# Start of the gated attention layer: first batch's row maxima moved to one PSUM bank pair, with batch 1's query and value projections, the turns and the query split interleaved among them

A Trainium2 kernel in raw Bass, reviewed for correctness before it was run.

## The reference

~~~python
import numpy as np
import jax
import jax.numpy as jnp
def _softmax(x, axis=-1):
    return jax.nn.softmax(x, axis=axis)
def _gelu(x):
    return jax.nn.gelu(x, approximate=True)
def _silu(x):
    return jax.nn.silu(x)
def _sigmoid(x):
    return jax.nn.sigmoid(x)
def _layernorm(x, axis=-1, eps=1e-05):
    m = jnp.mean(x, axis=axis, keepdims=True)
    v = jnp.var(x, axis=axis, keepdims=True)
    return (x - m) / jnp.sqrt(v + eps)
def _scatter_add(tgt, idx, src, axis=0):
    return tgt.at[idx].add(src)
def _segment_sum(src, seg, n):
    return jax.ops.segment_sum(src, seg, n)
kernel_name = 'mk_flamingo_gated_d2_seqx_r4_683667'
def setup_inputs(seed: int=0):
    np.random.seed(seed)
    _w = jnp.asarray
    def _rec_inputs():
        import jax
        import jax.numpy as jnp
        _rk = jax.random.key(seed)
        x = -0.000125 + 0.9999 * jax.random.normal(jax.random.fold_in(_rk, 1), (8, 256, 256), jnp.float32)
        _lenS = 256 - jax.random.randint(jax.random.fold_in(_rk, 7), (8,), 0, max(1, 256 // 4) + 1, jnp.int32)
        _lenS2 = 256 - jax.random.randint(jax.random.fold_in(_rk, 8), (8,), 0, max(1, 256 // 4) + 1, jnp.int32)
        _ctx_1024P = jax.random.normal(jax.random.fold_in(_rk, 11), (8, 16, 256), jnp.float32)
        _ctx_1024c = jax.random.dirichlet(jax.random.fold_in(_rk, 511), 0.3 * jnp.ones((16,), jnp.float32), (8, 256))
        _ctx_1024t = jnp.einsum('bsk,bkd->bsd', _ctx_1024c, _ctx_1024P)
        _ctx_1024t = _ctx_1024t * jax.lax.rsqrt(jnp.mean(jnp.square(_ctx_1024t)) + 1e-12) * 0.953939
        ctx_1024 = -1.52775e-05 + 0.999936 * (_ctx_1024t + 0.3 * jax.random.normal(jax.random.fold_in(_rk, 611), (8, 256, 256), jnp.float32))
        _g = jax.random.normal(jax.random.fold_in(_rk, 9001), (2, 2), jnp.float32)
        _g = jnp.sign(_g) * jnp.maximum(jnp.abs(_g), 1.0) + (_g == 0) * 1.0
        g_xattn = _g[0]
        g_ffn = _g[1]
        return (x, ctx_1024, g_xattn, g_ffn)
    x, ctx_1024, g_xattn, g_ffn = _rec_inputs()
    def _L0_xattn_setup():
        import jax, jax.numpy as jnp
        import numpy as np
        DECAY = 0.9
        key = jax.random.key(seed)
        k1, k2, k3 = jax.random.split(key, 3)
        B, S, D = (8, 1024, 256)
        q = jax.random.normal(k1, (B, S, D), dtype=jnp.float32)
        k = jax.random.normal(k2, (B, S, D), dtype=jnp.float32)
        v = jax.random.normal(k3, (B, S, D), dtype=jnp.float32)
        return {'q': q, 'k': k, 'v': v}
    _L0_xattn_all = _L0_xattn_setup()
    _L0_xattn_in = {k: v for k, v in _L0_xattn_all.items() if k in ()}
    del _L0_xattn_all
    def _L0_ffn_setup():
        import jax, jax.numpy as jnp
        import numpy as np
        E = 32
        H = 256
        I = 128
        G = 8
        TKG = 4
        TOPK = 8
        NSH = 2
        SCALE = 2.5
        key = jax.random.key(seed)
        ks = jax.random.split(key, 10)
        s = 0.02
        return {'hidden_states': jax.random.normal(ks[0], (2, 256, H), jnp.float32), 'gate_w': jax.random.normal(ks[1], (E, H), jnp.float32) * s, 'gate_bias': jax.random.normal(ks[2], (E,), jnp.float32) * s, 'w_gate': jax.random.normal(ks[3], (E, I, H), jnp.float32) * s, 'w_up': jax.random.normal(ks[4], (E, I, H), jnp.float32) * s, 'w_down': jax.random.normal(ks[5], (E, H, I), jnp.float32) * s, 'sh_gate': jax.random.normal(ks[6], (I * NSH, H), jnp.float32) * s, 'sh_up': jax.random.normal(ks[7], (I * NSH, H), jnp.float32) * s, 'sh_down': jax.random.normal(ks[8], (H, I * NSH), jnp.float32) * s}
    _L0_ffn_all = _L0_ffn_setup()
    _L0_ffn_in = {k: v for k, v in _L0_ffn_all.items() if k in ('gate_w', 'gate_bias', 'w_gate', 'w_up', 'w_down', 'sh_gate', 'sh_up', 'sh_down')}
    del _L0_ffn_all
    def _L1_xattn_setup():
        import jax, jax.numpy as jnp
        import numpy as np
        D_MODEL = 256
        N_HEADS = 16
        D_HEAD = D_MODEL // N_HEADS
        WINDOW = 128
        def _heads(x):
            B, S, _ = x.shape
            return x.reshape(B, S, N_HEADS, D_HEAD).transpose(0, 2, 1, 3)
        key = jax.random.key(seed)
        ks = jax.random.split(key, 11)
        B, S = (1, 1024)
        s = 1.0 / np.sqrt(D_MODEL)
        return {'query': jax.random.normal(ks[0], (B, S, D_MODEL), jnp.float32), 'key': jax.random.normal(ks[1], (B, S, D_MODEL), jnp.float32), 'value': jax.random.normal(ks[2], (B, S, D_MODEL), jnp.float32), 'Wq': jax.random.normal(ks[3], (D_MODEL, D_MODEL), jnp.float32) * s, 'bq': jnp.zeros((D_MODEL,), jnp.float32), 'Wk': jax.random.normal(ks[4], (D_MODEL, D_MODEL), jnp.float32) * s, 'bk': jnp.zeros((D_MODEL,), jnp.float32), 'Wv': jax.random.normal(ks[5], (D_MODEL, D_MODEL), jnp.float32) * s, 'bv': jnp.zeros((D_MODEL,), jnp.float32), 'Wo': jax.random.normal(ks[6], (D_MODEL, D_MODEL), jnp.float32) * s, 'bo': jnp.zeros((D_MODEL,), jnp.float32)}
    _L1_xattn_all = _L1_xattn_setup()
    _L1_xattn_in = {k: v for k, v in _L1_xattn_all.items() if k in ('Wq', 'bq', 'Wk', 'bk', 'Wv', 'bv', 'Wo', 'bo')}
    del _L1_xattn_all
    def _L1_ffn_setup():
        import jax, jax.numpy as jnp
        import numpy as np
        D_MODEL = 256
        HIDDEN = 1024
        N_ROUTING = 2
        key = jax.random.key(seed)
        ks = jax.random.split(key, 10)
        s = 0.02
        x = jax.random.normal(ks[0], (4, 1024, D_MODEL), dtype=jnp.float32)
        gate_w = jax.random.normal(ks[1], (N_ROUTING, D_MODEL), dtype=jnp.float32) * s
        w1 = jax.random.normal(ks[2], (N_ROUTING, D_MODEL, HIDDEN), dtype=jnp.float32) * s
        b1 = jax.random.normal(ks[3], (N_ROUTING, HIDDEN), dtype=jnp.float32) * s
        w2 = jax.random.normal(ks[4], (N_ROUTING, HIDDEN, D_MODEL), dtype=jnp.float32) * s
        b2 = jax.random.normal(ks[5], (N_ROUTING, D_MODEL), dtype=jnp.float32) * s
        sw1 = jax.random.normal(ks[6], (D_MODEL, HIDDEN), dtype=jnp.float32) * s
        sb1 = jax.random.normal(ks[7], (HIDDEN,), dtype=jnp.float32) * s
        sw2 = jax.random.normal(ks[8], (HIDDEN, D_MODEL), dtype=jnp.float32) * s
        sb2 = jax.random.normal(ks[9], (D_MODEL,), dtype=jnp.float32) * s
        return {'x': x, 'gate_w': gate_w, 'w1': w1, 'b1': b1, 'w2': w2, 'b2': b2, 'sw1': sw1, 'sb1': sb1, 'sw2': sw2, 'sb2': sb2}
    _L1_ffn_all = _L1_ffn_setup()
    _L1_ffn_in = {k: v for k, v in _L1_ffn_all.items() if k in ('gate_w', 'w1', 'b1', 'w2', 'b2', 'sw1', 'sb1', 'sw2', 'sb2')}
    del _L1_ffn_all
    return {'x': x, 'ctx_1024': ctx_1024, 'g_xattn': g_xattn, 'g_ffn': g_ffn, 'L0_ffn_gate_w': _L0_ffn_in['gate_w'], 'L0_ffn_gate_bias': _L0_ffn_in['gate_bias'], 'L0_ffn_w_gate': _L0_ffn_in['w_gate'], 'L0_ffn_w_up': _L0_ffn_in['w_up'], 'L0_ffn_w_down': _L0_ffn_in['w_down'], 'L0_ffn_sh_gate': _L0_ffn_in['sh_gate'], 'L0_ffn_sh_up': _L0_ffn_in['sh_up'], 'L0_ffn_sh_down': _L0_ffn_in['sh_down'], 'L1_xattn_Wq': _L1_xattn_in['Wq'], 'L1_xattn_bq': _L1_xattn_in['bq'], 'L1_xattn_Wk': _L1_xattn_in['Wk'], 'L1_xattn_bk': _L1_xattn_in['bk'], 'L1_xattn_Wv': _L1_xattn_in['Wv'], 'L1_xattn_bv': _L1_xattn_in['bv'], 'L1_xattn_Wo': _L1_xattn_in['Wo'], 'L1_xattn_bo': _L1_xattn_in['bo'], 'L1_ffn_gate_w': _L1_ffn_in['gate_w'], 'L1_ffn_w1': _L1_ffn_in['w1'], 'L1_ffn_b1': _L1_ffn_in['b1'], 'L1_ffn_w2': _L1_ffn_in['w2'], 'L1_ffn_b2': _L1_ffn_in['b2'], 'L1_ffn_sw1': _L1_ffn_in['sw1'], 'L1_ffn_sb1': _L1_ffn_in['sb1'], 'L1_ffn_sw2': _L1_ffn_in['sw2'], 'L1_ffn_sb2': _L1_ffn_in['sb2']}
def reference(x, ctx_1024, g_xattn, g_ffn, L0_ffn_gate_w, L0_ffn_gate_bias, L0_ffn_w_gate, L0_ffn_w_up, L0_ffn_w_down, L0_ffn_sh_gate, L0_ffn_sh_up, L0_ffn_sh_down, L1_xattn_Wq, L1_xattn_bq, L1_xattn_Wk, L1_xattn_bk, L1_xattn_Wv, L1_xattn_bv, L1_xattn_Wo, L1_xattn_bo, L1_ffn_gate_w, L1_ffn_w1, L1_ffn_b1, L1_ffn_w2, L1_ffn_b2, L1_ffn_sw1, L1_ffn_sb1, L1_ffn_sw2, L1_ffn_sb2):
    import jax
    import jax.numpy as jnp
    def _L0_xattn_ref(q, k, v):
        import jax, jax.numpy as jnp
        import numpy as np
        DECAY = 0.9
        kv = jnp.swapaxes(k * v, 0, 1)
        def step(r, kv_t):
            r = DECAY * r + kv_t
            return (r, r)
        r0 = jnp.zeros(q.shape[:1] + q.shape[2:], dtype=q.dtype)
        _, rs = jax.lax.scan(step, r0, kv)
        return q * jnp.swapaxes(rs, 0, 1)
    def _L0_ffn_ref(hidden_states, gate_w, gate_bias, w_gate, w_up, w_down, sh_gate, sh_up, sh_down):
        import jax, jax.numpy as jnp
        import numpy as np
        E = 32
        H = 256
        I = 128
        G = 8
        TKG = 4
        TOPK = 8
        NSH = 2
        SCALE = 2.5
        B, S, Hd = hidden_states.shape
        h = hidden_states.reshape(-1, Hd)
        logits = h.astype(jnp.float32) @ gate_w.T
        scores = jax.nn.sigmoid(logits)
        sc = scores + gate_bias
        grp = sc.reshape(-1, G, E // G)
        group_scores = jax.lax.top_k(grp, 2)[0].sum(-1)
        gidx = jax.lax.top_k(group_scores, TKG)[1]
        gmask = jnp.sum(jax.nn.one_hot(gidx, G, dtype=sc.dtype), axis=1)
        smask = jnp.repeat(gmask, E // G, axis=1)
        masked = jnp.where(smask > 0, sc, jnp.zeros_like(sc))
        tki = jax.lax.top_k(masked, TOPK)[1]
        tkw = jnp.take_along_axis(scores, tki, axis=1)
        tkw = tkw / (tkw.sum(-1, keepdims=True) + 1e-20)
        tkw = tkw * SCALE
        combine = (jax.nn.one_hot(tki, E, dtype=tkw.dtype) * tkw[..., None]).sum(1)
        g = jax.nn.silu(jnp.einsum('th,eih->tei', h, w_gate))
        u = jnp.einsum('th,eih->tei', h, w_up)
        routed = jnp.einsum('tei,ehi->th', g * u * combine[:, :, None], w_down)
        sg = jax.nn.silu(h @ sh_gate.T)
        shared = sg * (h @ sh_up.T) @ sh_down.T
        return (routed + shared).reshape(B, S, Hd)
    def _L1_xattn_ref(query, key, value, Wq, bq, Wk, bk, Wv, bv, Wo, bo):
        import jax, jax.numpy as jnp
        import numpy as np
        D_MODEL = 256
        N_HEADS = 16
        D_HEAD = D_MODEL // N_HEADS
        WINDOW = 128
        def _heads(x):
            B, S, _ = x.shape
            return x.reshape(B, S, N_HEADS, D_HEAD).transpose(0, 2, 1, 3)
        B, S, _ = query.shape
        q = _heads(query @ Wq.T + bq)
        k = _heads(key @ Wk.T + bk)
        v = _heads(value @ Wv.T + bv)
        scores = jnp.einsum('bhqd,bhkd->bhqk', q, k) / np.sqrt(D_HEAD).astype(np.float32)
        idx = jnp.arange(S)
        local = jnp.abs(idx[:, None] - idx[None, :]) <= WINDOW // 2
        scores = jnp.where(local[None, None, :, :], scores, -jnp.inf)
        attn = jax.nn.softmax(scores, axis=-1)
        ctx = jnp.einsum('bhqk,bhkd->bhqd', attn, v)
        ctx = ctx.transpose(0, 2, 1, 3).reshape(B, S, D_MODEL)
        return ctx @ Wo.T + bo
    def _L1_ffn_ref(x, gate_w, w1, b1, w2, b2, sw1, sb1, sw2, sb2):
        import jax, jax.numpy as jnp
        import numpy as np
        D_MODEL = 256
        HIDDEN = 1024
        N_ROUTING = 2
        B, S, D = x.shape
        xf = x.reshape(-1, D)
        gate_scores = xf @ gate_w.T
        gate_probs = jax.nn.softmax(gate_scores, axis=-1)
        top1 = jnp.argmax(gate_probs, axis=-1)
        one_hot = jax.nn.one_hot(top1, N_ROUTING, dtype=xf.dtype)
        masked = xf[None, :, :] * one_hot.T[:, :, None]
        h = jax.nn.relu(jnp.einsum('end,edh->enh', masked, w1) + b1[:, None, :])
        expert_out = jnp.einsum('enh,ehd->end', h, w2) + b2[:, None, :]
        routing_output = expert_out.sum(axis=0)
        shared = jax.nn.relu(xf @ sw1 + sb1) @ sw2 + sb2
        return (routing_output + shared).reshape(B, S, D)
    x = x + jnp.tanh(g_xattn[0]) * _L0_xattn_ref(_layernorm(x, axis=-1), ctx_1024, ctx_1024)
    x = x + jnp.tanh(g_ffn[0]) * _L0_ffn_ref(_layernorm(x, axis=-1), L0_ffn_gate_w, L0_ffn_gate_bias, L0_ffn_w_gate, L0_ffn_w_up, L0_ffn_w_down, L0_ffn_sh_gate, L0_ffn_sh_up, L0_ffn_sh_down)
    x = x + jnp.tanh(g_xattn[1]) * _L1_xattn_ref(_layernorm(x, axis=-1), ctx_1024, ctx_1024, L1_xattn_Wq, L1_xattn_bq, L1_xattn_Wk, L1_xattn_bk, L1_xattn_Wv, L1_xattn_bv, L1_xattn_Wo, L1_xattn_bo)
    x = x + jnp.tanh(g_ffn[1]) * _L1_ffn_ref(_layernorm(x, axis=-1), L1_ffn_gate_w, L1_ffn_w1, L1_ffn_b1, L1_ffn_w2, L1_ffn_b2, L1_ffn_sw1, L1_ffn_sb1, L1_ffn_sw2, L1_ffn_sb2)
    return x
_drawn_inputs = setup_inputs
def setup_inputs(seed=0):
    import zlib
    import numpy as np
    out = dict(_drawn_inputs(seed))
    spreads = {'g_ffn': (-1.0, 0.6),
     'L1_xattn_bq': (0.0, 2.0),
     'L1_xattn_bk': (0.0, 2.0),
     'L1_xattn_bv': (0.0, 0.8),
     'L1_xattn_bo': (0.0, 0.79)}
    factors = {'L0_ffn_gate_w': 8.0,
     'L0_ffn_gate_bias': 8.0,
     'L0_ffn_w_gate': 8.0,
     'L0_ffn_w_up': 8.0,
     'L0_ffn_w_down': 8.0,
     'L0_ffn_sh_gate': 8.0,
     'L0_ffn_sh_up': 8.0,
     'L0_ffn_sh_down': 8.0,
     'L1_ffn_gate_w': 6.243,
     'L1_ffn_w1': 5.347,
     'L1_ffn_b1': 8.0,
     'L1_ffn_w2': 4.314,
     'L1_ffn_b2': 33.09,
     'L1_ffn_sw1': 5.371,
     'L1_ffn_sb1': 22.791,
     'L1_ffn_sw2': 4.504,
     'L1_ffn_sb2': 42.595,
     'L1_xattn_Wq': 2.702}
    for name, (base, spread) in spreads.items():
        noise = np.random.default_rng([zlib.crc32(name.encode()), seed]).standard_normal(out[name].shape)
        drawn = base * np.exp(spread * noise) if base else spread * noise
        out[name] = jnp.asarray(drawn.astype(out[name].dtype))
    for name, factor in factors.items():
        out[name] = (out[name] * factor).astype(out[name].dtype)
    return out
~~~

## The kernel before

This version passed the check below.

Parts that the change does not touch are left out, as marked.

~~~python
from contextlib import ExitStack
import concourse.bass as bass
from concourse import mybir
F32 = mybir.dt.float32
F16 = mybir.dt.float16
BF16 = mybir.dt.bfloat16
ALU = mybir.AluOpType
ACT = mybir.ActivationFunctionType
AX = mybir.AxisListType
ds = bass.ds
P = 128
B, S, D = 8, 256, 256
TOK = B * S
NT = TOK // P
KC = D // P
CH = 512
NC = TOK // CH
CT = CH // P
E, INNER, GROUPS, TOP_GROUPS, TOP_K = 32, 128, 8, 4, 8
PER_GROUP = E // GROUPS
SHARED = 2
NE = E + SHARED
EW = 3 * D
HEADS, DH, WINDOW = 16, 16, 64
SPAN = P + WINDOW
HIDDEN, SOURCES = 1024, 3
BLOCKS = SOURCES * HIDDEN // P
QD = 2 * D
W1_COLS = BLOCKS * 2 * D
ATT_COLS = KC * (QD + QD + D + D)
REST = W1_COLS + ATT_COLS
PIECES = 16
PW = REST // PIECES
WS = 64.0
EPS = 1e-5
DECAY = 0.9
SCALE = 2.5
NEG = -1e30
R_G, R_BIAS = 0, 4
R_BV = R_BIAS + E
R_BO = R_BV + D
R_B2 = R_BO + D
ROWS = R_B2 + SOURCES * D
C_BQ, C_BK, C_B1 = 0, 4, 8
C_GW = C_B1 + BLOCKS
C_GD = C_GW + KC * E
COLS = C_GD + KC * 2
class Count:
    def __init__(self, engine, sem):
        self.engine, self.sem, self.at = engine, sem, 0
    def inc(self, ins):
        ins.then_inc(self.sem, 1)
        self.at = self.at + 1
        return ins
    def wait(self):
        self.engine.wait_ge(self.sem, self.at)
def since(engine, sem, count):
    if not isinstance(count, int) or count > 0:
        engine.wait_ge(sem, count)
def flat(t):
    return t[:, :, :].rearrange("p a n -> p (a n)")
def one(a):
    return a.rearrange("p a n -> p (a n)")
def two_layers(nc, x, ctx_in, ctxT_in, wexp, wrest, rows_in, cols_in, out):
    st = ExitStack()
    with st:
        def sb(name, shape, dt=F32):
            return st.enter_context(nc.sbuf_tensor(name, shape, dt))
        def sem(name):
            return st.enter_context(nc.semaphore(name))
        PAIRS = NE // 2
        UNITS = 2 * NC
        LAST = PAIRS - 1
        X = sb("X", [P, NT, D])
        TM = sb("TM", [P, NT, D])
# ... lines 76 to 93 left out
        shift = sb("shift", [P, NT])
        hT_hi = sb("hT_hi", [P, KC, TOK], F16)
        hT_lo = sb("hT_lo", [P, KC, TOK], F16)
        uT_hi = sb("uT_hi", [P, KC, TOK], F16)
        uT_lo = sb("uT_lo", [P, KC, TOK], F16)
# ... lines 99 to 133 left out
        PT = flat(TM)[:, 0:8 * 2 * SPAN].rearrange("p (n h q) -> p n h q", n=4, h=2)
        HV = DH + 1
# ... lines 136 to 151 left out
        A_Q = W1_COLS
        A_K = A_Q + KC * QD
        A_V = A_K + KC * QD
        A_O = A_V + KC * D
        s0_hi, s0_lo, s1_hi, s1_lo = (t[:, :, 0:CH] for t in (sT_hi, sT_lo, uT_hi, uT_lo))
        second_mask = sT_hi[:, 0, CH:2 * CH]
        ps = st.enter_context(nc.psum_tensor("ps", [P, 8, 512], F32))
# ... lines 159 to 184 left out
        bias_rows, bias_added, bias2_added = sem("bias_rows"), sem("bias_added"), sem("bias2_added")
        q_done, k_done, v_done = sem("q_done"), sem("k_done"), sem("v_done")
        tq_done, tk_done, qh_done, kh_done = sem("tq_done"), sem("tk_done"), sem("qh_done"), sem("kh_done")
        alone_zero, alone_loaded, v_hi_done = sem("alone_zero"), sem("alone_loaded"), sem("v_hi_done")
        q_ready, k_ready, v_ready = sem("q_ready"), sem("k_ready"), sem("v_ready")
        rows_done, max_done = sem("rows_done"), sem("max_done")
        nm_turned, nm_ready = sem("nm_turned"), sem("nm_ready")
        sT_done, exp_done, masked = sem("sT_done"), sem("exp_done"), sem("masked")
        p_hi_done, p_split, av_done, av_read = sem("p_hi_done"), sem("p_split"), sem("av_done"), sem("av_read")
        cx_ready, cx_turned, c_hi_done, c_split = sem("cx_ready"), sem("cx_turned"), sem("c_hi_done"), sem("c_split")
        o_done, x_added = sem("o_done"), sem("x_added")
        gd_ready, diff_done, mask_ready, sources_ready = \
            sem("gd_ready"), sem("diff_done"), sem("mask_ready"), sem("sources_ready")
        h_done, relu_done, h_hi_done, h_split = sem("h_done"), sem("relu_done"), sem("h_hi_done"), sem("h_split")
        d_done, y_added = sem("d_done"), sem("y_added")
        MASKED_AHEAD, SPLIT_AHEAD, D_AHEAD, Y_AHEAD = 1, 2, 4, 1
        LOOPED = (B - 4) // 2 * 2
        GATES_AFTER, FIRST_UNITS = (3, 5), (5, 7)
        TURN_ROWS, TURN, TURN_HI, TURN_LO = (6, 12), (8, 14), (9, 15), (10, 16)
        HALF = NT // 2
        EARLY = 4
        FFN_EARLY = 12
        def turn_bank(n):
            return n if n < 2 else 5 + (n - 2) % 3
        def later(i):
            return not isinstance(i, int) or i > 0
        def last_pair(i):
            return isinstance(i, int) and i == LAST
        def last_chunk(c):
            return isinstance(c, int) and c == NC - 1
        def within(b):
            return not isinstance(b, int) or b < B
        def rows_bank(b, n):
            return 2 if later(b) or n % 2 == 0 else 0
        block = st.enter_context(nc.Block())
        @block.sync
        def _(sp):
            sp.dma_start(rows[:, :], rows_in.broadcast_to([P, ROWS])).then_inc(rows_loaded, 16)
            for q in range(4):
                sp.dma_start(TM[:, 4 * q:4 * q + 4, :], ctx_in[:, 4 * q:4 * q + 4, :]).then_inc(ctx_loaded[q], 16)
                sp.dma_start(X[:, 4 * q:4 * q + 4, :], x[:, 4 * q:4 * q + 4, :]).then_inc(x_in[q], 16)
            sp.dma_start(cols[:, :], cols_in).then_inc(cols_loaded, 16)
            for k in range(2):
                sp.dma_start(ew_raw[:, k, :], wexp[k, :, :]).then_inc(ew_loaded[k], 16)
            sp.dma_start(pc_raw[:, :], wrest[:, 0:PW]).then_inc(pc_loaded, 16)
            sp.wait_ge(x_mixed, B)
            sp.dma_start(flat(TM), ctxT_in).then_inc(ctxT_loaded, 16)
            def next_experts(i):
                for k in range(2):
                    sp.wait_ge(ew_split[k], i + 1)
                    sp.dma_start(ew_raw[:, k, :], one(wexp[ds(2 * i + 2 + k, 1), :, :].rearrange("a p n -> p a n")))\
                        .then_inc(ew_loaded[k], 16)
            with sp.Fori(0, PIECES - 1) as i:
                next_experts(i)
                sp.wait_ge(pc_split, i + 1)
                sp.dma_start(pc_raw[:, :], wrest[:, ds((i + 1) * PW, PW)]).then_inc(pc_loaded, 16)
            next_experts(LAST - 1)
            def set_apart(b):
                sp.wait_ge(q_ready, b + 1)
                since(sp, exp_done, 8 * b)
                for j in range(4):
# ... lines 246 to 255 left out
        def _(pool):
# ... lines 257 to 322 left out
            def mask(b, n):
# ... lines 324 to 326 left out
                def cut(a, size, base, sign):
                    w = PT[:, n % 4, :, a:a + size]
                    return nc.gpsimd.affine_select(out=w, in_=w, pattern=[[0, 2], [-sign, size]], base=base,
                                                   channel_multiplier=sign, compare_op=ALU.is_ge, fill=0.0)
                cut(0, WINDOW, WINDOW, -1)
# ... lines 332 to 374 left out
        def _(act):
# ... lines 376 to 392 left out
            for b in range(B):
# ... lines 394 to 397 left out
                last.then_inc(mix_scaled, 1)
            def turn_hi(t, n, bank):
                act.wait_ge(t.turned, n + 1)
                nc.scalar.activation(hT_hi[:, :, ds(n * 2 * P, 2 * P)],
                                     ps[:, bank, :].rearrange("p (k n) -> p k n", k=KC), ACT.Copy)\
                    .then_inc(t.hi_done, 1)
# ... lines 404 to 455 left out
            def query_key(b, par):
                act.wait_ge(q_done, b + 1)
                since(act, q_ready, b)
                for g in range(4):
                    last = nc.scalar.activation(tq[:, g * D:g * D + D], ps[:, g // 2, (g % 2) * D:(g % 2) * D + D],
                                                ACT.Identity, bias=bq4[:, g:g + 1], scale=0.25 / WS)
                last.then_inc(tq_done, 1)
                act.wait_ge(tq_done, b + 1)
                nc.scalar.activation(qh, tq, ACT.Copy).then_inc(qh_done, 1)
                act.wait_ge(k_done, b + 1)
# ... lines 466 to 522 left out
        def _(dve):
# ... lines 524 to 612 left out
            nc.vector.scalar_tensor_tensor(gw_lo[:, :], cols[:, C_GW:C_GW + KC * E], WS, gw_hi[:, :], ALU.mult,
                                           ALU.subtract).then_inc(gw_split, 1)
            def turn_rows(t, n, at=None):
                if at is None:
                    since(dve, t.turned, n - 1)
# ... lines 618 to 622 left out
                last.then_inc(t.rows_ready, 1)
            def turn_lo(t, n, bank):
                dve.wait_ge(t.hi_done, n + 1)
                cut = ds(n * 2 * P, 2 * P)
                nc.vector.tensor_tensor(hT_lo[:, :, cut], ps[:, bank, :].rearrange("p (k n) -> p k n", k=KC),
                                        hT_hi[:, :, cut], ALU.subtract).then_inc(t.lo_done, 1)
            def weights_lo(k, n):
                dve.wait_ge(ew_hi_done[k], n + 1)
# ... lines 631 to 729 left out
            def add_down(i, u):
                dve.wait_ge(down_done, i * UNITS + u + 1)
                e = 2 * i + u // NC
                for t in range(CT):
                    tile = (u % NC) * CT + t
                    of = weight[:, e, tile:tile + 1] if isinstance(i, int) else weight[:, ds(e, 1), tile]
                    last = nc.vector.scalar_tensor_tensor(
                        X[:, tile, :], ps[:, 4 + 2 * (u % 2) + t // 2, (t % 2) * D:(t % 2) * D + D], of,
                        X[:, tile, :], ALU.mult, ALU.add)
                last.then_inc(added, 1)
            def chunk_stats(u):
                dve.wait_ge(added, LAST * UNITS + u + 1)
                for t in range(CT):
                    last = tile_stats((u % NC) * CT + t)
                return last
            def more_constants():
                step.inc(nc.vector.tensor_tensor(gd[:, :], cols[:, C_GD + 1:C_GD + 4:2], cols[:, C_GD:C_GD + 3:2],
# ... lines 747 to 765 left out
            def pair(i):
                for u in range(UNITS):
                    if not last_pair(i) or u < UNITS - 2:
                        gated(i * UNITS + u + 2, u + 2)
                    if last_pair(i) and u == UNITS - 2:
                        dve.wait_ge(rstd_ready, 5)
                        turn_rows(turns[1], 0)
                        turn_rows(turns[1], 1)
                    add_down(i, u)
                    if u == 0 and later(i):
                        weights_lo(1, i)
                    if not later(i) and u < 6:
                        router_parts[u]()
                    if u == 2 and later(i) and not last_pair(i):
                        piece_lo(i)
                    if u == 4 and not last_pair(i):
# ... lines 782 to 794 left out
            with dve.Fori(1, LAST) as i:
                pair(i)
            pair(LAST)
            chunk_stats(UNITS - 2)
            step.inc(chunk_stats(UNITS - 1))
            step.wait()
            moments(EARLY, NT)
            for par in range(2):
                nc.vector.memset(V2[par][:, :, DH], 1.0)
                last = nc.vector.memset(V2[par][:, :, DH + HV], 0.0)
            step.inc(last)
            step.wait()
            def split_queries(b):
                dve.wait_ge(qh_done, b + 1)
                since(dve, alone_loaded, 64 * b)
                nc.vector.scalar_tensor_tensor(qs, qh, slotm[:, 0:1], tq, ALU.mult, ALU.add).then_inc(q_ready, 1)
            def split_values(b, par):
                dve.wait_ge(v_done, b + 1)
                step.inc(nc.vector.scalar_tensor_tensor(
                    vt.rearrange("p (k n) -> p k n", k=2), ps[:, 4, :].rearrange("p (k n) -> p k n", k=2), 1.0 / WS,
                    rows[:, R_BV:R_BV + D].unsqueeze(1).broadcast_to([P, 2, D]), ALU.mult, ALU.add))
                step.wait()
                vh = vt.rearrange("p (n d) -> p n d", d=DH)
                nc.vector.tensor_copy(V2[par][:, :, 0:DH], vh).then_inc(v_hi_done, 1)
            def maxima(b, n):
                qt, gp, jp = n // 4, (n // 2) % 2, n % 2
                dve.wait_ge(rows_done, 8 * b + n + 1)
                a = rows_bank(b, n)
                o = nm[:, qt, gp * 8 + jp * 4:gp * 8 + jp * 4 + 4].rearrange("p (j g) -> p j g", j=2)
                nc.vector.tensor_reduce(o, ps[:, a:a + 2, 0:2 * SPAN].rearrange("p a (g q) -> p a g q", g=2),
                                        AX.X, ALU.max, negate=True).then_inc(max_done, 1)
            def context_lo(b):
                dve.wait_ge(c_hi_done, b + 1)
                nc.vector.tensor_tensor(cT_lo, ps[:, 5, :].rearrange("p (k n) -> p k n", k=KC), cT_hi,
                                        ALU.subtract).then_inc(c_split, 1)
            def add_attention(b):
                dve.wait_ge(o_done, b + 1)
                dve.wait_ge(bias_added, b + 1)
                xb = flat(X[:, ds(2 * b, 2), :])
                nc.vector.scalar_tensor_tensor(xb, ps[:, 4, :], tgw[:, 1:2], xb, ALU.mult, ALU.add)\
                    .then_inc(x_added, 1)
            def batch_stats(b):
                dve.wait_ge(x_added, b + 1)
                tile_stats(2 * b)
                return tile_stats(2 * b + 1)
            def half_context(b, half):
                dve.wait_ge(av_done, 8 * b + 4 * half + 4)
                for qt in range(2):
                    last = nc.vector.tensor_reduce(
                        avs[:, qt, :, :], ps[:, 6 + qt, 0:8 * 2 * HV].rearrange("p (h s d) -> p h d s", h=8, s=2),
                        AX.X, ALU.add)
                last.then_inc(av_read, 1)
                dve.wait_ge(av_read, 2 * b + half + 1)
                step.inc(nc.vector.reciprocal(rc[:, :, :], avs[:, :, :, DH]))
                step.wait()
# ... lines 850 to 861 left out
            def attend(b, par):
                for n in range(8):
# ... lines 864 to 867 left out
                    if within(b + 1):
                        maxima(b + 1, n)
                    if n == 2 and later(b):
                        context_lo(b - 1)
                    if n == 4 and later(b):
                        add_attention(b - 1)
                    if n == 3 and not within(b + 1):
                        moments(0, FFN_EARLY)
                    if n in (4, 5) and not within(b + 1):
                        dve.wait_ge(rstd_ready, 7)
                        since(dve, turns[2].turned, n - 4)
                        turn_rows(turns[2], n - 4, 0)
                    if n in (5, 6) and not within(b + 1):
                        turn_lo(turns[2], n - 5, 3)
                probabilities_lo(b, 6)
                if within(b + 1):
                    turn_maxima(b + 1)
                probabilities_lo(b, 7)
                if within(b + 2):
                    split_queries(b + 2)
                if later(b):
                    batch_stats(b - 1)
                half_context(b, 1)
                if within(b + 2):
                    split_values(b + 2, par)
            STEPS = 3
            def turn_two(n):
                turn_lo(turns[1], n, turn_bank(n))
                turn_lo(turns[1], n + 1, turn_bank(n + 1))
            split_queries(0)
            dve.wait_ge(rstd_ready, 6)
            turn_rows(turns[1], 2)
            turn_rows(turns[1], 3)
            for n in range(8):
                maxima(0, n)
                if n == 1:
                    split_values(0, 0)
                if n in (1, 3, 5):
                    turn_two(n + 1)
                if n in (1, 3):
                    turn_rows(turns[1], n + 3)
                    turn_rows(turns[1], n + 4)
            turn_maxima(0)
            split_queries(1)
            split_values(1, 1)
            attend(0, 0)
            base = step.at
            with dve.Fori(0, LOOPED // 2) as i:
                for par in (1, 0):
                    step.at = base + 2 * STEPS * i + STEPS * (1 - par)
                    attend(2 * i + 2 - par, par)
            step.at = base + STEPS * LOOPED
            for b in range(LOOPED + 1, B):
                attend(b, b % 2)
            context_lo(B - 1)
            add_attention(B - 1)
            def source(c, n):
                cc = ds(c * CH, CH)
                if n == 0:
                    dve.wait_ge(diff_done, c + 1)
                    nc.vector.tensor_scalar(second_mask, ps[:, 2, :], 0.0, None, ALU.is_gt).then_inc(mask_ready, 1)
                    dve.wait_ge(mask_ready, c + 1)
                if n in (1, 2):
                    mine, of = ((s1_hi, hT_hi), (s1_lo, hT_lo))[n - 1]
                    nc.vector.tensor_tensor(mine, of[:, :, cc], second_mask.unsqueeze(1).broadcast_to([P, KC, CH]),
                                            ALU.mult).then_inc(sources_ready, 1)
                if n in (3, 4):
                    mine, of, other = ((s0_hi, hT_hi, s1_hi), (s0_lo, hT_lo, s1_lo))[n - 3]
                    dve.wait_ge(sources_ready, 4 * c + n - 2)
                    nc.vector.tensor_tensor(mine, of[:, :, cc], other, ALU.subtract).then_inc(sources_ready, 1)
            def add_switched(c):
# ... lines 939 to 945 left out
            def switched_chunk(c):
                for u in range(BLOCKS):
# ... lines 948 to 952 left out
                    nc.vector.tensor_tensor(H_lo[:, u % 4, :], act_s[:, u % 2, :], H_hi[:, u % 4, :], ALU.subtract)\
                        .then_inc(h_split, 1)
                    if u == 0 and later(c):
                        add_switched(c - 1)
                    source(c, u)
                    if u == 5 and not later(c):
                        step.inc(batch_stats(B - 1))
                        step.wait()
                        moments(FFN_EARLY, NT)
                    if u in TURN_ROWS and not last_chunk(c):
                        dve.wait_ge(rstd_ready, 8)
                        turn_rows(turns[2], 2 * c + 2 + TURN_ROWS.index(u), 0)
                    if u in TURN_LO and not last_chunk(c):
                        turn_lo(turns[2], 2 * c + 2 + TURN_LO.index(u), 3)
# ... lines 967 to 972 left out
        def _(pe):
            pe.sem_inc(d_done, D_AHEAD)
            def three(o, a_hi, a_lo, b_hi, b_lo, start, stop, **kw):
                nc.tensor.matmul(o, a_hi, b_hi, start=start, stop=False, **kw)
                nc.tensor.matmul(o, a_hi, b_lo, start=False, stop=False, **kw)
                return nc.tensor.matmul(o, a_lo, b_hi, start=False, stop=stop, **kw)
            pe.wait_ge(decay_ready, 2)
            for q in range(4):
                pe.wait_ge(squares_ready, q + 1)
                with pe.Fori(2 * q, 2 * q + 2) as b:
# ... lines 983 to 986 left out
                    nc.tensor.matmul(o[1], decay[:, 0:P], sq[1], start=False, stop=True).then_inc(scan_done, 1)
            def turn(t, n, at, bank):
                pe.wait_ge(t.rows_ready, n + 1)
                for k in range(KC):
                    for h in range(2):
                        last = nc.tensor.transpose(ps[:, bank, k * 2 * P + h * P:k * 2 * P + h * P + P],
                                                   stage[:, 2 * at + h, k * P:k * P + P], ident[:, 0:P])
                last.then_inc(t.turned, 1)
            def gate_up(i, u):
# ... lines 996 to 1000 left out
                for which in range(2):
                    for k in range(KC):
                        w = slice(which * D + k * P, which * D + k * P + P)
                        last = three(ps[:, 2 * which + u % 2, :], ew_hi[:, buf, w], ew_lo[:, buf, w],
                                     hT_hi[:, k, c], hT_lo[:, k, c], k == 0, k == KC - 1)
                last.then_inc(gate_up_done, 1)
            def down(i, u):
# ... lines 1008 to 1010 left out
                since(pe, added, n - 1)
                if not later(i) and u == 1:
                    pe.wait_ge(gate_tanh_done, 1)
                for t in range(CT):
# ... lines 1015 to 1019 left out
            def pair(i):
                for u in range(UNITS):
                    if not last_pair(i) or u < UNITS - 2:
                        gate_up(i, u + 2)
                    down(i, u)
# ... lines 1025 to 1028 left out
            for n in range(NT // 2):
                since(pe, turns[0].lo_done, n - 2)
                if n < 4:
                    pe.wait_ge(mix_done, 4 + n + 1)
                pe.wait_ge(odd_rows_ready, n + 1)
                turn(turns[0], n, n % 2, 4 + n % 3)
                if n in GATES_AFTER:
                    u = GATES_AFTER.index(n)
                    pe.wait_ge(turns[0].lo_done, 2 * u + 2)
                    gate_up(0, u)
            pe.wait_ge(gw_split, 2)
            for t in range(NT):
                if t % 2 == 0:
                    pe.wait_ge(turns[0].lo_done, t // 2 + 1)
                c = slice(t * P, t * P + P)
                for k in range(KC):
                    w = slice(k * E, k * E + E)
                    last = three(ps[:, 7, t * E:t * E + E], hT_hi[:, k, c], hT_lo[:, k, c], gw_hi[:, w], gw_lo[:, w],
                                 k == 0, k == KC - 1)
            last.then_inc(logits_done, 1)
            pair(0)
            with pe.Fori(1, LAST) as i:
                pair(i)
            pair(LAST)
            pe.wait_ge(turns[1].lo_done, 1)
            pe.wait_ge(consts_ready, 1)
            pe.wait_ge(ctx_split, UNITS)
            def project_wide(b, at, bank, hi, lo, done):
                for g in range(4):
                    for k in range(KC):
                        w = slice(at + k * QD + g * P, at + k * QD + g * P + P)
                        last = three(ps[:, bank + g // 2, (g % 2) * D:(g % 2) * D + D], wr_hi[:, w], wr_lo[:, w],
                                     hi[:, k, ds(b * S, S)], lo[:, k, ds(b * S, S)], k == 0, k == KC - 1)
                last.then_inc(done, 1)
            def project_queries(b):
                project_wide(b, A_Q, 0, hT_hi, hT_lo, q_done)
            def project_keys(b):
                project_wide(b, A_K, 2, uT_hi, uT_lo, k_done)
            def project_values(b):
                since(pe, v_ready, b)
                since(pe, x_added, b - 2)
                for kt in range(2):
                    for k in range(KC):
                        w = slice(A_V + k * D, A_V + k * D + D)
                        c = ds(b * S + kt * P, P)
                        last = three(ps[:, 4, kt * D:kt * D + D], uT_hi[:, k, c], uT_lo[:, k, c], wr_hi[:, w],
                                     wr_lo[:, w], k == 0, k == KC - 1)
                last.then_inc(v_done, 1)
            def by_group(t):
                return t.rearrange("p (g n) -> p g n", g=4)
            def score_rows(b, par, n):
                qt, gp, jp = n // 4, (n // 2) % 2, n % 2
                if n == 0:
                    pe.wait_ge(q_ready, b + 1)
                    pe.wait_ge(kh_done, b + 1)
                elif later(b) or n >= 2:
                    pe.wait_ge(max_done, 8 * b + n if later(b) else n - 1)
                for jj in range(2):
                    j = 2 * jp + jj
                    bank = rows_bank(b, n) + jj
                    sl = slice(32 * j, 32 * j + 32)
                    nc.tensor.matmul(ps[:, bank, 0:2 * SPAN], identb[:, :], maskb[:, qt, :], start=True,
                                     stop=False, skip_group_check=True)
                    for gg in range(2):
                        last = nc.tensor.matmul(
                            ps[:, bank, gg * SPAN:gg * SPAN + SPAN],
                            by_group(qs)[sl, 2 * gp + gg, qt * P:qt * P + P],
                            by_group(kh[par])[sl, 2 * gp + gg, qt * WINDOW:qt * WINDOW + SPAN],
                            start=False, stop=(gg == 1), skip_group_check=True)
                last.then_inc(rows_done, 1)
            def score_columns(b, par, n):
                g, jp = n // 2, n % 2
                if n == 0 and within(b + 1):
                    pe.wait_ge(tq_done, b + 2)
                else:
                    pe.wait_ge(exp_done, 8 * b + n)
                for jj in range(2):
                    j = 2 * jp + jj
                    bank = jj
                    at_h = (g // 2) * 8 + j * 2 + g % 2
                    for kt in range(2):
                        o = ps[:, bank, kt * SPAN:kt * SPAN + SPAN]
                        q = by_group(alone[j])[:, g, kt * WINDOW:kt * WINDOW + SPAN]
                        keys = slice(kt * P, kt * P + P)
                        nc.tensor.matmul(o, headsel[:, at_h, :], nmT[:, kt * WINDOW:kt * WINDOW + SPAN],
                                         start=True, stop=False)
                        nc.tensor.matmul(o, by_group(kh[par])[:, g, keys], q, start=False, stop=False)
                        last = nc.tensor.matmul(o, by_group(kl[par])[:, g, keys], q, start=False, stop=True)
                last.then_inc(sT_done, 1)
            def values(b, par, n):
                g, jp = n // 2, n % 2
                pe.wait_ge(p_split, 8 * b + n + 1)
                if n % 4 == 0:
                    since(pe, av_read, 2 * b + n // 4)
                for jj in range(2):
                    h = 4 * g + 2 * jp + jj
                    w = slice((h % 8) * 2 * HV, (h % 8 + 1) * 2 * HV)
                    v = [V2[par][:, kt * HEADS + h, :] for kt in range(2)]
                    for bank, full, q_full, part, q_part, rows_part in (
                            (6, 0, slice(0, P), 1, slice(SPAN, SPAN + WINDOW), slice(WINDOW, P)),
                            (7, 1, slice(SPAN + WINDOW, 2 * SPAN), 0, slice(P, SPAN), slice(0, WINDOW))):
                        for first, p in ((True, P_hi), (False, P_lo)):
                            nc.tensor.matmul(ps[:, bank, w], p[:, n % 4, jj, q_full], v[full], start=first,
                                             stop=False, skip_group_check=True)
                        for end, p in ((False, P_hi), (True, P_lo)):
                            last = nc.tensor.matmul(ps[rows_part, bank, w], p[:, n % 4, jj, q_part], v[part],
                                                    start=False, stop=end, skip_group_check=True)
                last.then_inc(av_done, 1)
# ... lines 1137 to 1143 left out
            def project_out(b):
                pe.wait_ge(c_split, b + 1)
                if within(b + 2):
                    pe.wait_ge(v_ready, b + 3)
                else:
                    pe.wait_ge(v_ready, B)
                    pe.wait_ge(x_added, b)
# ... lines 1151 to 1156 left out
                last.then_inc(o_done, 1)
            sources = ((hT_hi, hT_lo), (s0_hi, s0_lo), (s1_hi, s1_lo))
            def difference(c):
                cc = ds(c * CH, CH)
                for k in range(KC):
                    last = three(ps[:, 2, :], gd_hi[:, k, :], gd_lo[:, k, :], hT_hi[:, k, cc], hT_lo[:, k, cc],
                                 k == 0, k == KC - 1)
                last.then_inc(diff_done, 1)
            def hidden(c, u):
                which = u // (HIDDEN // P)
                hi, lo = sources[which]
                since(pe, relu_done, c * BLOCKS + u - 1)
                if u == HIDDEN // P:
                    pe.wait_ge(sources_ready, 4 * c + 4)
                cc = slice(0, CH) if which else ds(c * CH, CH)
                for k in range(KC):
                    a = u * 2 * D + k * P
                    last = three(ps[:, u % 2, :], wr_hi[:, a:a + P], wr_lo[:, a:a + P], hi[:, k, cc], lo[:, k, cc],
                                 k == 0, k == KC - 1)
                last.then_inc(h_done, 1)
# ... lines 1177 to 1187 left out
            def chunk(c):
                for u in range(BLOCKS):
                    if u + 2 < BLOCKS:
                        hidden(c, u + 2)
                    elif not last_chunk(c):
                        if u + 2 == BLOCKS:
                            pe.wait_ge(turns[2].lo_done, 2 * c + 4)
# ... lines 1195 to 1208 left out
            def turn_maxima(b):
                pe.wait_ge(max_done, 8 * b + 8)
                since(pe, c_split, b - 1)
                for qt in range(2):
                    last = nc.tensor.transpose(ps[0:HEADS, 5, qt * P:qt * P + P], nm[:, qt, :], ident[:, 0:P])
                last.then_inc(nm_turned, 1)
            def attend(b, par):
# ... lines 1216 to 1218 left out
                for n in range(8):
                    score_columns(b, par, n)
                    if within(b + 1):
                        score_rows(b + 1, 1 - par, n)
                    if n == 1 and later(b):
                        turn_context(b - 1)
                    if n == 3 and later(b):
                        project_out(b - 1)
                    if n == 3:
# ... lines 1228 to 1230 left out
                    if n in (5, 6) and not within(b + 1):
                        since(pe, turns[2].lo_done, n - 5)
                        turn(turns[2], n - 5, 0, 3)
                values(b, par, 4)
                if within(b + 2):
                    pe.wait_ge(exp_done, 8 * b + 8)
                    project_queries(b + 2)
                values(b, par, 5)
                if within(b + 1):
                    turn_maxima(b + 1)
                else:
                    first_hidden()
                if within(b + 2):
                    project_keys(b + 2)
                values(b, par, 6)
                if within(b + 2):
                    project_values(b + 2)
                values(b, par, 7)
            def turn_two(m):
                for n in (m, m + 1):
                    since(pe, turns[1].lo_done, n - 2 if n >= 5 else 0)
                    turn(turns[1], n, n % 2, turn_bank(n))
            pe.wait_ge(turns[1].lo_done, 2)
            project_queries(0)
            project_keys(0)
            pe.wait_ge(added, PAIRS * UNITS)
            project_values(0)
            for n in range(8):
                score_rows(0, 0, n)
                if n in (1, 3, 5):
                    turn_two(n + 1)
            pe.wait_ge(max_done, 8)
            project_queries(1)
            turn_maxima(0)
            project_keys(1)
            project_values(1)
            pe.wait_ge(turns[1].lo_done, NT // 2)
            attend(0, 0)
            with pe.Fori(0, LOOPED // 2) as i:
                attend(2 * i + 1, 1)
                attend(2 * i + 2, 0)
            for b in range(LOOPED + 1, B):
                attend(b, b % 2)
            turn_context(B - 1)
            project_out(B - 1)
            pe.wait_ge(x_added, B)
            with pe.Fori(0, NC - 1) as c:
                chunk(c)
            chunk(NC - 1)
def _layout(a):
    import numpy as np
    c = np.ascontiguousarray
    def halves(w):
        return w.reshape(KC, P, -1).transpose(1, 0, 2).reshape(P, -1)
    x = c(a["x"].reshape(NT, P, D).transpose(1, 0, 2))
    ctx = c(a["ctx_1024"].reshape(NT, P, D).transpose(1, 0, 2))
    ctxT = c(halves(a["ctx_1024"].reshape(TOK, D).T))
    experts = []
    for s in range(SHARED):
        cut = slice(s * P, s * P + P)
        experts.append(np.concatenate([halves(a["L0_ffn_sh_gate"][cut].T), halves(a["L0_ffn_sh_up"][cut].T),
                                       a["L0_ffn_sh_down"][:, cut].T], 1))
    for e in range(E):
# ... lines 1294 to 1309 left out
    cols = c(np.concatenate([a["L1_xattn_bq"][twice].reshape(4, P).T, a["L1_xattn_bk"][twice].reshape(4, P).T, b1,
                             halves(a["L0_ffn_gate_w"].T), halves(a["L1_ffn_gate_w"].T)], 1))
    return {"x": x, "ctx": ctx, "ctxT": ctxT, "wexp": wexp, "wrest": wrest, "rows": rows, "cols": cols}
def kernel(**inputs):
    import numpy as np
# ... lines 1315 to 1318 left out
    args = [nc.dram_tensor(f"in_{n}", v.shape, F32, kind="ExternalInput").ap() for n, v in packed.items()]
    out = nc.dram_tensor("out_x", [P, NT, D], F32, kind="ExternalOutput").ap()
    two_layers(nc, *args, out)
    r = run_bass_kernel_spmd(nc, [{f"in_{n}": v for n, v in packed.items()}], core_ids=[0])
    return r.results[0]["out_x"].reshape(P, NT, D).transpose(1, 0, 2).reshape(B, S, D)
~~~

## The change

The opening of the attention phase is tightened by keeping the first batch's row scores in banks 2 and 3 for all eight steps. This leaves banks 0 and 1 free, so batch 1's query projection runs in two halves between the score steps, and its value projection follows at step 5. The layernorm turns move one step earlier, and the vector engine forms batch 1's queries inside the loop instead of after it. Tensor work thus fills the time in which the score banks wait for their maxima after steps 0 to 5, and the first `attend` starts sooner.

~~~diff
--- before.py
+++ after.py
@@ -213,10 +213,8 @@
         def last_chunk(c):
             return isinstance(c, int) and c == NC - 1
         def within(b):
             return not isinstance(b, int) or b < B
-        def rows_bank(b, n):
-            return 2 if later(b) or n % 2 == 0 else 0
         block = st.enter_context(nc.Block())
         @block.sync
         def _(sp):
             sp.dma_start(rows[:, :], rows_in.broadcast_to([P, ROWS])).then_inc(rows_loaded, 16)
@@ -818,9 +816,9 @@
                 nc.vector.tensor_copy(V2[par][:, :, 0:DH], vh).then_inc(v_hi_done, 1)
             def maxima(b, n):
                 qt, gp, jp = n // 4, (n // 2) % 2, n % 2
                 dve.wait_ge(rows_done, 8 * b + n + 1)
-                a = rows_bank(b, n)
+                a = 2
                 o = nm[:, qt, gp * 8 + jp * 4:gp * 8 + jp * 4 + 4].rearrange("p (j g) -> p j g", j=2)
                 nc.vector.tensor_reduce(o, ps[:, a:a + 2, 0:2 * SPAN].rearrange("p a (g q) -> p a g q", g=2),
                                         AX.X, ALU.max, negate=True).then_inc(max_done, 1)
             def context_lo(b):
@@ -899,17 +897,18 @@
             turn_rows(turns[1], 2)
             turn_rows(turns[1], 3)
             for n in range(8):
                 maxima(0, n)
-                if n == 1:
+                if n == 0:
                     split_values(0, 0)
-                if n in (1, 3, 5):
-                    turn_two(n + 1)
-                if n in (1, 3):
-                    turn_rows(turns[1], n + 3)
+                if n in (0, 2, 4):
+                    turn_two(n + 2)
+                if n in (0, 2):
                     turn_rows(turns[1], n + 4)
+                    turn_rows(turns[1], n + 5)
+                if n == 5:
+                    split_queries(1)
             turn_maxima(0)
-            split_queries(1)
             split_values(1, 1)
             attend(0, 0)
             base = step.at
             with dve.Fori(0, LOOPED // 2) as i:
@@ -1052,17 +1051,18 @@
             pair(LAST)
             pe.wait_ge(turns[1].lo_done, 1)
             pe.wait_ge(consts_ready, 1)
             pe.wait_ge(ctx_split, UNITS)
-            def project_wide(b, at, bank, hi, lo, done):
-                for g in range(4):
+            def project_wide(b, at, bank, hi, lo, done, groups=range(4)):
+                for g in groups:
                     for k in range(KC):
                         w = slice(at + k * QD + g * P, at + k * QD + g * P + P)
                         last = three(ps[:, bank + g // 2, (g % 2) * D:(g % 2) * D + D], wr_hi[:, w], wr_lo[:, w],
                                      hi[:, k, ds(b * S, S)], lo[:, k, ds(b * S, S)], k == 0, k == KC - 1)
-                last.then_inc(done, 1)
-            def project_queries(b):
-                project_wide(b, A_Q, 0, hT_hi, hT_lo, q_done)
+                    if g == 3:
+                        last.then_inc(done, 1)
+            def project_queries(b, groups=range(4)):
+                project_wide(b, A_Q, 0, hT_hi, hT_lo, q_done, groups)
             def project_keys(b):
                 project_wide(b, A_K, 2, uT_hi, uT_lo, k_done)
             def project_values(b):
                 since(pe, v_ready, b)
@@ -1080,13 +1080,13 @@
                 qt, gp, jp = n // 4, (n // 2) % 2, n % 2
                 if n == 0:
                     pe.wait_ge(q_ready, b + 1)
                     pe.wait_ge(kh_done, b + 1)
-                elif later(b) or n >= 2:
-                    pe.wait_ge(max_done, 8 * b + n if later(b) else n - 1)
+                else:
+                    pe.wait_ge(max_done, 8 * b + n)
                 for jj in range(2):
                     j = 2 * jp + jj
-                    bank = rows_bank(b, n) + jj
+                    bank = 2 + jj
                     sl = slice(32 * j, 32 * j + 32)
                     nc.tensor.matmul(ps[:, bank, 0:2 * SPAN], identb[:, :], maskb[:, qt, :], start=True,
                                      stop=False, skip_group_check=True)
                     for gg in range(2):
@@ -1254,17 +1254,19 @@
             project_queries(0)
             project_keys(0)
             pe.wait_ge(added, PAIRS * UNITS)
             project_values(0)
+            pe.wait_ge(tq_done, 1)
             for n in range(8):
                 score_rows(0, 0, n)
-                if n in (1, 3, 5):
-                    turn_two(n + 1)
-            pe.wait_ge(max_done, 8)
-            project_queries(1)
+                if n in (0, 2, 4):
+                    turn_two(n + 2)
+                if n in (1, 3):
+                    project_queries(1, (n - 1, n))
+                if n == 5:
+                    project_values(1)
             turn_maxima(0)
             project_keys(1)
-            project_values(1)
             pe.wait_ge(turns[1].lo_done, NT // 2)
             attend(0, 0)
             with pe.Fori(0, LOOPED // 2) as i:
                 attend(2 * i + 1, 1)
~~~

## The check

The check is the build for the chip, then a run in the instruction-level simulator with its race detector on. The run must end, and the outputs must be finite and agree with the reference within bounds. The ways it can end:

A. it passes
B. a data race: two accesses to the same memory (SBUF, PSUM or DRAM) that nothing orders, a PSUM bank conflict among them
C. a semaphore race: a wait that different increments can meet, or an increment or clear that is not ordered with a wait and can change what the wait sees
D. deadlock or hang: instructions wait on each other for ever, whether the build finds the cycle, the simulator stops, or the run times out
E. NaN or inf turns up in an output or on the way
F. wrong values: finite, but they differ from the reference by more than the check allows
G. a read of memory that was never written or still holds another tile's data, or an access out of bounds
H. the build refuses the kernel: no space, an operand or instruction that the hardware rules do not allow, or a check of the builder such as low-precision accumulation
I. the chip stops the program with an error

## The review, before the run

**Banks 2 and 3 (row scores).** `score_rows(0, 0, n)` now always writes `bank = 2 + jj`. It waits on `max_done` at `8 * b + n`, so for b = 0 step n starts only after `maxima(0, n - 1)` has read the pair. Step 0 waits for `kh_done`, which follows the read of the keys in these banks. `project_keys(1)` comes after `turn_maxima(0)`, which waits for `max_done` 8. Safe.

**Banks 0 and 1 (queries).** `project_queries(1, (0, 1))` at n = 1 fills bank 0, and groups (2, 3) at n = 3 fill bank 1. The new `pe.wait_ge(tq_done, 1)` covers ScalarE's read of batch 0. `q_done` rises once per batch, at `g == 3`, so it reaches 2 at n = 3. The projection reads hT columns 256 to 511, which is turn 1, covered by `lo_done` 2. Safe.

**Bank 4 (values).** `project_values(1)` at n = 5 waits for `v_ready` 1. `split_values(0, 0)` runs at n = 0 on VectorE and starts the chain to it. The reuse of `vt` is ordered through the same wait and `v_done` 2. Safe, assuming the hidden `v_ready` producer does not depend on the end of this loop.

**Banks 5 to 7 (turns).** `turn_two` at n = 0, 2, 4 handles turns 2 to 7. Turns 5, 6 and 7 wait for `lo_done` 3, 4 and 5, which free their banks. Rows 2 and 3 are staged before the loop, rows 4 and 5 at n = 0, and rows 6 and 7 at n = 2. Each is staged before PE asks for it. `turn_maxima(0)` takes bank 5 only after `max_done` 8, which follows `turn_lo(5)`.

**Deadlock.** VectorE at n = 5 waits for `qh_done` 2. That needs ScalarE's `query_key(1)` up to its `qh` copy, which comes before its `k_done` wait. `q_done` 2 is already issued at PE's n = 3. In the old order VectorE needed `turn_hi` 7 before `max_done` 8, hence before `q_done` 2, so ScalarE must already run all turns before `query_key(1)`. PE has issued all turns by n = 4. No cycle found.

**tq and qh.** ScalarE waits for `q_ready` 1 before rewriting them for batch 1. Safe.

**qs (least trust).** There is one `qs`. The keys are indexed `kh[par]`, but the queries are read as `by_group(qs)[sl, 2 * gp + gg, qt * P:qt * P + P]` without parity. Its readers are the four `alone` DMAs and every `score_rows` of the batch. Its writer is `split_queries`, which waits for `qh_done` and `alone_loaded`. The second wait covers the DMAs, but neither covers PE.

The old order closed this by position. `split_queries(1)` stood after `maxima(0, 7)`, whose `rows_done` 8 shows that all eight steps had read `qs`. The steady state keeps the rule, with `split_queries(b + 2)` after all eight `maxima(b + 1, n)`.

Now `if n == 5: split_queries(1)` follows `maxima(0, 5)`, which proves only `rows_done` 6. The same maximum raises `max_done` to 6 and releases `score_rows(0, 0, 6)`. That step reads groups 2 and 3, columns 128 to 255, on partitions 0 to 63. VectorE is free at the same point to overwrite all of `qs` with batch 1. `qh_done` 2 depends on PE's n = 3 and the turns up to n = 4, and `alone_loaded` 64 on batch 0's query copies. Neither implies `rows_done` 7, so the read and the write are unordered.

Step 7 waits for `max_done` 7, which VectorE raises after the split in program order. It therefore reads batch 1's queries against batch 0's keys. Those maxima only shift the softmax, so the numeric damage may partly cancel or may overflow. The unordered access at step 6 is visible to the race detector first.

**Other.** Shapes and dtypes are unchanged. The `step` count is the same, since the same `split_values` calls precede `base = step.at`.

A 4%, B 87%, C 1%, D 3%, E 1%, F 3%, G 0.5%, H 0.3%, I 0.2%.

Forecast: B

## The result

The version failed with a data race.

~~~text
RaceCondition: Single-core race (core 0)
WRITE(H_hi) without proper synchronization with prior op READ(H_hi) which is PE instruction #3582, but this WRITE is only synchronized with PE instructions through #3568.
Prior Instruction I-4973 :  PE Matmult out=[dt.float32@ps_set+1024:[[4096, 128], [1, 192]]] in=[dt.float16@H_lo_set+576:[[2048, 32], [1, 192]], dt.float16@H_hi_set+640:[[2048, 32], [1, 128]]] start_tensor_calc=False stop_tensor_calc=False tile_size=(32, 128) tile_position=(0, 0) 
Current Instruction I-2603 : DVE TensorScalarPtr wait:S[alone_loaded]>=64 out=[dt.float16@H_hi_set:[[2048, 128], [1, 1024]]] in=[dt.float16@sT_lo_set+3072:[[4096, 128], [1, 1024]], dt.float32@slotm_set:[[1, 128], [1, 1]], dt.float32@sT_hi_set:[[2048, 128], [1, 1024]]] op0=AluOpType.mult reverse0=False op1=AluOpType.add reverse1=False apply_transpose=False is_tensor_scalar_addr=False is_scalar_tensor_tensor=True is_tensor_tensor_scan=False negate_second_output=False  update:S[q_ready]++1
~~~

## The repair

A later version passed the same check. Against the failing version:

~~~diff
--- before.py
+++ after.py
@@ -899,21 +899,20 @@
             for n in range(8):
                 maxima(0, n)
                 if n == 0:
                     split_values(0, 0)
                 if n in (0, 2, 4):
                     turn_two(n + 2)
                 if n in (0, 2):
                     turn_rows(turns[1], n + 4)
                     turn_rows(turns[1], n + 5)
-                if n == 5:
-                    split_queries(1)
             turn_maxima(0)
+            split_queries(1)
             split_values(1, 1)
             attend(0, 0)
             base = step.at
             with dve.Fori(0, LOOPED // 2) as i:
                 for par in (1, 0):
                     step.at = base + 2 * STEPS * i + STEPS * (1 - par)
                     attend(2 * i + 2 - par, par)
             step.at = base + STEPS * LOOPED
             for b in range(LOOPED + 1, B):
~~~

## Why

**The two instructions.** The write in the message updates `q_ready`, multiplies by `slotm`, adds, and waits for `alone_loaded` at 64. That is the instruction in `split_queries(b)`, whose wait is `since(dve, alone_loaded, 64 * b)`, so b = 1. Its output, the first 1024 columns of `H_hi` on 128 partitions, is what the code calls `qs`. The declaration of `qs` is left out, but the operands match.

The read decodes to one matmul of `score_rows(0, 0, n)`. The output offset 1024 is bank 2, with 512 fp32 per bank. The `H_hi` offset 640 is 2 * 256 + 128, hence group 2 and qt = 1, so gp = 1 and gg = 0. Tile position (0, 0) with 32 rows gives j = 0, hence jp = 0 and jj = 0. With n = 4 * qt + 2 * gp + jp this is n = 6. The `H_lo` offset 576 is 2 * 256 + 64, which agrees with `qt * WINDOW`.

**Why nothing orders them.** In VectorE's order the loop runs `maxima(0, 5)` and then, under `if n == 5:`, `split_queries(1)`. `maxima(0, 5)` waits for `rows_done` 6, which the last matmul of step 5 raises. The split's own waits are `qh_done` 2, which now rests on PE's projection at n = 3, and `alone_loaded` 64. None of them covers a matmul of step 6 or 7. Before the change PE issued `project_queries(1)` after all eight steps, so `qh_done` 2 covered their reads too, beside the split's position; the change took away both covers.

The tool's two numbers fit this count:

- The last matmul of step 5 is #3568.
- `project_values(1)` then issues 2 * 2 * 3 = 12 matmuls, #3569 to #3580.
- The mask matmul of step 6 is #3581.
- The first query matmul of step 6 is #3582, the read named in the message.

This takes waits as not numbered, which the exact fit supports.

**Step 7.** The message names only step 6. Step 7 is ordered, but the wrong way. It waits for `max_done` 7, which `maxima(0, 6)` raises after the split in VectorE's order. By the code it reads batch 1's queries against batch 0's keys.

**The repair.** It deletes `if n == 5:` with its `split_queries(1)` and places `split_queries(1)` after `turn_maxima(0)`. `maxima(0, 7)` now stands ahead of the split, and it waits for `rows_done` 8, raised by the last matmul of step 7. PE issues the steps in order, so every read of batch 0's `qs` precedes the write. This cures step 7 as well as step 6, and puts the split back where VectorE had it before the change. Its position now covers the reads, although `qh_done` 2 still rests on n = 3. The steady state keeps the same rule: `split_queries(b + 2)` follows all of `maxima(b + 1, n)`.

**What the repair keeps.** The repair keeps the fixed bank 2, the `groups` argument, the new `tq_done` wait, the earlier turns and `project_values(1)` at n = 5. The repaired version passed, so none of these breaks the check without the early split.

**What is not settled.** How far the output would have moved is not run. The maxima shift the exponent, and the code divides by a sum of the same probabilities, so part of the error could cancel. Range loss in the hidden exponent and split lines cannot be ruled out.

## On a chip

Yes, it can do harm on a chip: the Architecture page of the Trainium skill says that engines run in parallel and meet only through semaphores, so step 6 could read batch 0's queries, batch 1's, or a mixture. By the code's own order step 7 would read batch 1's queries, giving wrong maxima for the heads and the query tile of that step. The size of the resulting output error is not run.

## The review in hindsight

The review forecast B and named the split and the reads of step 6, to which the tool's two instructions belong. The deciding step was to ask what stands between the readers and the writer of the single buffer `qs`: "The old order closed this by position." It then counted that `split_queries(1)` after `maxima(0, 5)` "proves only `rows_done` 6", while steps 6 and 7 had yet to read.

The details hold against the message. Step 6 reads group 2 and columns 128 to 255 of it, which is the reported offset 640. The split's other waits were traced to PE's n = 3 and to batch 0's query copies, and neither reaches step 6.

One small omission: "releases `score_rows(0, 0, 6)`" skips `project_values(1)`, which PE issues first. Those 12 matmuls account for most of the gap of 14 between the tool's two numbers. They add no ordering on `qs`, so the conclusion stands.

A second omission: of the split's waits the review says "neither covers PE". That holds for steps 6 and 7 in the new order. In the old order `qh_done` 2 rested on a projection that PE issued after all eight steps, so that wait covered the reads beside the split's position, and moving the projection removed this cover.

## What to carry to other kernels

When an instruction is moved earlier in one engine's stream, list every wait that its old place put in front of it, ask what its own waits still prove if their producers have moved too, and check that each reader of its output buffer is still covered. Here one protection was a neighbour's `rows_done` wait, lost when the split moved. The other was the split's own `qh_done` wait, which stopped covering steps 5 to 7 when `project_queries(1)` moved to n = 1 and n = 3 and the last turns to n = 4. Compare the semaphore value proved at the new place, here 6, with the value that the last reader raises, here 8. A buffer without a second copy, such as `qs` beside `kh[par]`, is the first place to look when the next batch's work is pulled forward.
